# Start-up reordering of the attention and MoE kernel: V and router projections fused over six PSUM banks, weight loads and waits moved, last-block combines delayed

A Trainium2 kernel in raw Bass, reviewed for correctness before it was run.

## The reference

~~~python
import numpy as np
import jax
import jax.numpy as jnp
def _softmax(x, axis=-1):
    return jax.nn.softmax(x, axis=axis)
def _gelu(x):
    return jax.nn.gelu(x, approximate=True)
def _silu(x):
    return jax.nn.silu(x)
def _sigmoid(x):
    return jax.nn.sigmoid(x)
def _layernorm(x, axis=-1, eps=1e-05):
    m = jnp.mean(x, axis=axis, keepdims=True)
    v = jnp.var(x, axis=axis, keepdims=True)
    return (x - m) / jnp.sqrt(v + eps)
def _scatter_add(tgt, idx, src, axis=0):
    return tgt.at[idx].add(src)
def _segment_sum(src, seg, n):
    return jax.ops.segment_sum(src, seg, n)
kernel_name = 'mk_prb_d1_jaxref_r8_31189b'
def setup_inputs(seed: int=0):
    np.random.seed(seed)
    _w = jnp.asarray
    def _L0_attn_setup():
        import jax, jax.numpy as jnp
        import numpy as np
        import math
        D_MODEL = 128
        NUM_HEADS = 16
        HEAD_DIM = D_MODEL // NUM_HEADS
        ROPE_THETA = 10000.0
        def _rope_tables(seq_len, dim, theta=ROPE_THETA):
            inv = 1.0 / theta ** (jnp.arange(0, dim, 2, dtype=jnp.float32) / dim)
            t = jnp.arange(seq_len, dtype=jnp.float32)
            f = jnp.outer(t, inv)
            cos = jnp.repeat(jnp.cos(f), 2, axis=-1)
            sin = jnp.repeat(jnp.sin(f), 2, axis=-1)
            return (cos, sin)
        def _rotate_half(x):
            x1 = x[..., ::2]
            x2 = x[..., 1::2]
            return jnp.stack((-x2, x1), axis=-1).reshape(x.shape)
        key = jax.random.key(seed)
        ks = jax.random.split(key, 5)
        scale = 1.0 / math.sqrt(D_MODEL)
        return {'x': jax.random.normal(ks[0], (2, 256, D_MODEL), dtype=jnp.float32), 'W_Q': jax.random.normal(ks[1], (D_MODEL, D_MODEL), dtype=jnp.float32) * scale, 'W_K': jax.random.normal(ks[2], (D_MODEL, D_MODEL), dtype=jnp.float32) * scale, 'W_V': jax.random.normal(ks[3], (D_MODEL, D_MODEL), dtype=jnp.float32) * scale, 'W_O': jax.random.normal(ks[4], (D_MODEL, D_MODEL), dtype=jnp.float32) * scale}
    _L0_attn_in = _L0_attn_setup()
    def _L0_ffn_setup():
        import jax, jax.numpy as jnp
        import numpy as np
        B, S, H = (2, 256, 128)
        E_ROUTED = 8
        TOP_K = 2
        I = 256
        key = jax.random.key(seed)
        ks = jax.random.split(key, 9)
        s = 0.02
        return {'x': jax.random.normal(ks[0], (B, S, H), dtype=jnp.float32), 'shared_gate': jax.random.normal(ks[1], (I, H), dtype=jnp.float32) * s, 'shared_up': jax.random.normal(ks[2], (I, H), dtype=jnp.float32) * s, 'shared_down': jax.random.normal(ks[3], (H, I), dtype=jnp.float32) * s, 'gate_w': jax.random.normal(ks[4], (E_ROUTED, H, I), dtype=jnp.float32) * s, 'up_w': jax.random.normal(ks[5], (E_ROUTED, H, I), dtype=jnp.float32) * s, 'down_w': jax.random.normal(ks[6], (E_ROUTED, I, H), dtype=jnp.float32) * s, 'router_w': jax.random.normal(ks[7], (E_ROUTED, H), dtype=jnp.float32) * s, 'routing_bias': jnp.zeros((E_ROUTED,), dtype=jnp.float32)}
    _L0_ffn_in = _L0_ffn_setup()
    _d = {'L0_attn_x': _L0_attn_in['x'], 'L0_attn_W_Q': _L0_attn_in['W_Q'], 'L0_attn_W_K': _L0_attn_in['W_K'], 'L0_attn_W_V': _L0_attn_in['W_V'], 'L0_attn_W_O': _L0_attn_in['W_O'], 'L0_ffn_shared_gate': _L0_ffn_in['shared_gate'], 'L0_ffn_shared_up': _L0_ffn_in['shared_up'], 'L0_ffn_shared_down': _L0_ffn_in['shared_down'], 'L0_ffn_gate_w': _L0_ffn_in['gate_w'], 'L0_ffn_up_w': _L0_ffn_in['up_w'], 'L0_ffn_down_w': _L0_ffn_in['down_w'], 'L0_ffn_router_w': _L0_ffn_in['router_w'], 'L0_ffn_routing_bias': _L0_ffn_in['routing_bias']}
    _x0 = _d['L0_attn_x']
    _d['L0_attn_x'] = jax.random.normal(jax.random.fold_in(jax.random.key(seed), 1), (8, 256, 128), dtype=_x0.dtype)
    del _x0
    return _d
def reference(L0_attn_x, L0_attn_W_Q, L0_attn_W_K, L0_attn_W_V, L0_attn_W_O, L0_ffn_shared_gate, L0_ffn_shared_up, L0_ffn_shared_down, L0_ffn_gate_w, L0_ffn_up_w, L0_ffn_down_w, L0_ffn_router_w, L0_ffn_routing_bias):
    def _L0_attn_ref(x, W_Q, W_K, W_V, W_O):
        import jax, jax.numpy as jnp
        import numpy as np
        import math
        D_MODEL = 128
        NUM_HEADS = 16
        HEAD_DIM = D_MODEL // NUM_HEADS
        ROPE_THETA = 10000.0
        def _rope_tables(seq_len, dim, theta=ROPE_THETA):
            inv = 1.0 / theta ** (jnp.arange(0, dim, 2, dtype=jnp.float32) / dim)
            t = jnp.arange(seq_len, dtype=jnp.float32)
            f = jnp.outer(t, inv)
            cos = jnp.repeat(jnp.cos(f), 2, axis=-1)
            sin = jnp.repeat(jnp.sin(f), 2, axis=-1)
            return (cos, sin)
        def _rotate_half(x):
            x1 = x[..., ::2]
            x2 = x[..., 1::2]
            return jnp.stack((-x2, x1), axis=-1).reshape(x.shape)
        B, L, _ = x.shape
        def proj(W):
            return jnp.einsum('bld,ed->ble', x, W).reshape(B, L, NUM_HEADS, HEAD_DIM).transpose(0, 2, 1, 3)
        q, k, v = (proj(W_Q), proj(W_K), proj(W_V))
        cos, sin = _rope_tables(L, HEAD_DIM)
        cos = cos[None, None].astype(x.dtype)
        sin = sin[None, None].astype(x.dtype)
        q = q * cos + _rotate_half(q) * sin
        k = k * cos + _rotate_half(k) * sin
        scores = jnp.einsum('bhqd,bhkd->bhqk', q, k) / math.sqrt(HEAD_DIM)
        attn = jax.nn.softmax(scores, axis=-1)
        ctx = jnp.einsum('bhqk,bhkd->bhqd', attn, v)
        ctx = ctx.transpose(0, 2, 1, 3).reshape(B, L, D_MODEL)
        return jnp.einsum('bld,ed->ble', ctx, W_O)
    def _L0_ffn_ref(x, shared_gate, shared_up, shared_down, gate_w, up_w, down_w, router_w, routing_bias):
        import jax, jax.numpy as jnp
        import numpy as np
        B, S, H = (2, 256, 128)
        E_ROUTED = 8
        TOP_K = 2
        I = 256
        b, s, h = x.shape
        shared = jnp.einsum('bsi,hi->bsh', jax.nn.silu(jnp.einsum('bsh,ih->bsi', x, shared_gate)) * jnp.einsum('bsh,ih->bsi', x, shared_up), shared_down)
        logits = jnp.einsum('bsh,eh->bse', x, router_w) + routing_bias
        probs = jax.nn.sigmoid(logits)
        scores, indices = jax.lax.top_k(probs, TOP_K)
        scores = scores / jnp.sum(scores, axis=-1, keepdims=True)
        t = b * s
        xf = x.reshape(t, h)
        idx = indices.reshape(t, TOP_K)
        sc = scores.reshape(t, TOP_K)
        w = jnp.zeros((t, E_ROUTED), dtype=x.dtype)
        w = w.at[jnp.arange(t)[:, None], idx].add(sc)
        g = jax.nn.silu(jnp.einsum('th,ehi->tei', xf, gate_w))
        u = jnp.einsum('th,ehi->tei', xf, up_w)
        combined = jnp.einsum('tei,eih,te->th', g * u, down_w, w)
        return shared + combined.reshape(b, s, h)
    x = L0_attn_x
    xn = _layernorm(x, axis=-1)
    x = x + _L0_attn_ref(xn, L0_attn_W_Q, L0_attn_W_K, L0_attn_W_V, L0_attn_W_O) + _L0_ffn_ref(xn, L0_ffn_shared_gate, L0_ffn_shared_up, L0_ffn_shared_down, L0_ffn_gate_w, L0_ffn_up_w, L0_ffn_down_w, L0_ffn_router_w, L0_ffn_routing_bias)
    return x
_drawn_inputs = setup_inputs
def setup_inputs(seed=0):
    import zlib
    import numpy as np
    out = dict(_drawn_inputs(seed))
    spreads = {'L0_ffn_routing_bias': (0.0, 0.8)}
    factors = {'L0_ffn_shared_gate': 6.531,
     'L0_ffn_shared_up': 6.215,
     'L0_ffn_shared_down': 6.148,
     'L0_ffn_gate_w': 8.0,
     'L0_ffn_up_w': 8.0,
     'L0_ffn_down_w': 8.0,
     'L0_ffn_router_w': 8.0}
    for name, (base, spread) in spreads.items():
        noise = np.random.default_rng([zlib.crc32(name.encode()), seed]).standard_normal(out[name].shape)
        drawn = base * np.exp(spread * noise) if base else spread * noise
        out[name] = jnp.asarray(drawn.astype(out[name].dtype))
    for name, factor in factors.items():
        out[name] = (out[name] * factor).astype(out[name].dtype)
    return out
~~~

## The kernel before

This version passed the check below.

Parts that the change does not touch are left out, as marked.

~~~python
import concourse.bass as bass
from concourse import mybir
from contextlib import ExitStack
def attention_moe_kernel(nc, x, w_proj, w_gu, w_dn, r_bias, rope, pick, shapes, out, xs, ys):
    fp32 = mybir.dt.float32
    fr = mybir.dt.float32r
    i32 = mybir.dt.int32
    ALU = mybir.AluOpType
    ACT = mybir.ActivationFunctionType
    AX = mybir.AxisListType
    TOK, D = x.shape
    NE = 8
    NX = NE + 1
    BLK = 512
    NB = TOK // BLK
    T = TOK // 128
    TB = BLK // 128
    SEQ = 256
    HEADS, HD = 16, 8
    SCALE = HD ** -0.5
    EPS = 1e-5
    PV, PO, PR = 512, 640, 768
    WP = w_proj.shape[1]
    TERMS = 3 * HD
    TERMS_MAX = TERMS + 2
    NT = 40
    BATCHES = [0, 4, 4, 2]
    assert sum(BATCHES) * 4 == NT and NT * 128 == xs.shape[0]
    PER = BATCHES[1]
    with ExitStack() as ctx:
        def sb(name, shape, dt=fp32):
            return ctx.enter_context(nc.sbuf_tensor(name, shape, dt))
        def sem(name):
            return ctx.enter_context(nc.semaphore(name))
        xr = sb("xr", [128, T, 128])
        xh = sb("xh", [128, TOK], fr)
        xl = sb("xl", [128, TOK], fr)
        wp_h = sb("wp_h", [128, WP], fr)
# ... lines 39 to 96 left out
        sc = ctx.enter_context(nc.psum_tensor("sc", [128, 4, 512], fp32))
        gu_p = ctx.enter_context(nc.psum_tensor("gu_p", [128, 2, 512], fp32))
        acc = ctx.enter_context(nc.psum_tensor("acc", [128, 512], fp32))
        misc = ctx.enter_context(nc.psum_tensor("misc", [128, 512], fp32))
# ... lines 101 to 126 left out
        ys_v = ys.rearrange("(i p) d -> p i d", p=128)
        def tok(n):
            return bass.ds(n * BLK, BLK)
        def after(eng, sem_, count):
# ... lines 131 to 138 left out
        def rows_bank(b):
            return gu_p[:, 1, :] if b == 0 else acc[:, :]
        def first_step(n):
            return 16 if tiles(n) == 0 else 4 if late(n) else 0
        def late(n):
            return isinstance(n, int) and n == NB - 1
        def shared_step(n, u):
            if late(n):
                return 16 if u == 0 else None
            return (16, 18)[u]
        def shared_banks(n, u):
            return (acc[:, :], misc[:, :]) if u == 1 and not late(n) else (gu_p[:, 0, :], gu_p[:, 1, :])
        def context_bank(n, hb):
            return misc if late(n) or hb % 2 else acc
        def stored(eng, it, b):
            eng.wait_ge(y_st[b % 2], (batch0(it) // 2 + b // 2 + 1) * 16 if isinstance(it, int) else (it - 1) * 8 * PER + (b // 2 + 1) * 16)
        block = ctx.enter_context(nc.Block())
        @block.sync
        def _(sp):
            for j in range(4):
                sp.dma_start(xr[:, 4 * j:4 * j + 4, :], x_v[:, 4 * j:4 * j + 4, :]).then_inc(ld_x[j], 16)
                if j == 0:
                    sp.dma_start(cst[:, :], shapes).then_inc(ld_c, 16)
            sp.dma_start(rbias[:, :], r_bias.rearrange("(a e) -> a e", a=1).to_broadcast([128, NE])).then_inc(ld_rb, 16)
            sp.dma_start(rope_t[:, :, :], rope).then_inc(ld_rope, 16)
            sp.wait_ge(zero_ok, 1)
            sp.dma_start(xs_v, mx[:, :].rearrange("p (a d) -> p a d", a=1).to_broadcast([128, NT, 128])).then_inc(xs0, 16)
            sp.dma_start(dn[:, :], w_dn).then_inc(ld_dn, 16)
            def load_rows(q, b):
                sp.dma_start(xs_t[:, b % 2, :, :], xs_v[:, bass.ds(q * 4, 4), :]).then_inc(ld_xs[b % 2], 16)
            def store_rows(q, b):
                sp.wait_ge(ty_ok, q + 1)
                sp.dma_start(ys_v[:, bass.ds(q * 4, 4), :], yb[:, b % 2, :].rearrange("p (j d) -> p j d", j=4)).then_inc(y_st[b % 2], 16)
            def maxima_rows(it, half):
                sp.wait_ge(nmh_ok, it * 2 + half + 1)
                sp.wait_ge(nml_ok, it * 2 + half + 1)
                for hb in (2 * half, 2 * half + 1):
                    for k, part in enumerate((nmh, nml)):
                        sp.dma_start(qst.bitcast(fp32)[TERMS + k:TERMS + k + 97:32, hb, :],
                                     part.bitcast(fp32)[16 * hb:16 * hb + 16, :]).then_inc(mrow[half], 16)
            def body(it, last):
                n = tiles(it) // 4
                for b in range(2, n):
                    sp.wait_ge(tx_ok, batch0(it) + b - 1)
                    load_rows(batch0(it) + b, b)
                if n > 2:
# ... lines 185 to 189 left out
                if not last:
                    if isinstance(it, int):
                        sp.wait_ge(sent, 16 * 2 * T)
                    for b in range(2):
                        load_rows(batch0(it + 1) + b, b)
# ... lines 195 to 198 left out
            for n in range(NB):
                sp.wait_ge(sum_ok, n + 1)
                sp.dma_start(out_v[:, n * TB:n * TB + TB, :], xr[:, n * TB:n * TB + TB, :]).then_inc(st_out, 16)
            sp.wait_ge(st_out, 16 * NB)
        @block.gpsimd
        def _(pool):
            def rope_sum(n, w):
                pool.wait_ge(rope_ok, n * 2 + w + 1)
                pool.tensor_tensor(rot[w][0], *rot[w], ALU.add).then_inc(qk_ok, 1)
            def low_part(n, w):
                pool.wait_ge(vh_ok, n * 2 + w + 1)
                pool.tensor_tensor(vl[:, w, :], rot[w][0], vh.bitcast(fp32)[:, w, :], ALU.subtract).then_inc(vl_ok, 1)
            def values(n):
                after(pool, pv_ok, n * 4)
                pool.tensor_copy(v_aug[:, :, :, 0:HD], v_all[:, bass.ds(n * TB, TB), :].rearrange("p t (h d) -> p t h d", d=HD)).then_inc(vaug_ok, 1)
            pool.memset(mx[:, :], 0.0).then_inc(zero_ok, 1)
            pool.memset(one[:, :], 1.0).then_inc(one_ok, 1)
            pool.memset(v_aug[:, :, :, :], 1.0).then_inc(vone_ok, 1)
            pool.wait_ge(wph_ok, 1)
            pool.tensor_tensor(wp_l[:, :], wp_raw, wp_h.bitcast(fp32)[:, :], ALU.subtract).then_inc(wpl_ok, 1)
            for e in range(NX):
                pool.wait_ge(guh_ok, e + 1)
                cols = slice(512 * e, 512 * e + 512)
                pool.tensor_tensor(gu_l[:, cols], gu_raw[:, cols], gu_h.bitcast(fp32)[:, cols], ALU.subtract).then_inc(gul_ok, 1)
                if e in (4, 6):
                    rope_sum(0, e // 2 - 2)
                    low_part(0, e // 2 - 2)
            pool.wait_ge(vone_ok, 1)
            pool.wait_ge(vall_ok, 4)
            values(0)
            pool.wait_ge(xs0, 16)
            pool.wait_ge(pos_ok, 1)
            def send(t):
                for s in range(2):
                    pool.indirect_dma_start(out=xs, out_offset=bass.IndirectOffsetOnAxis(ap=pos[:, s, t:t + 1], axis=0),
                                            in_=xn[:, t, :], in_offset=None).then_inc(sent, 16)
            def body(it, last):
                if not last:
                    rope_sum(it + 1, 0)
                    low_part(it + 1, 0)
                    rope_sum(it + 1, 1)
                    low_part(it + 1, 1)
                    if isinstance(it, int):
                        for t in range(13, T):
                            send(t)
# ... lines 244 to 246 left out
            body(0, False)
            with pool.Fori(1, NB - 1) as it:
                body(it, False)
            stored(pool, NB - 1, 0)
            stored(pool, NB - 1, 1)
            for t in range(T):
                for s in range(2):
                    pool.indirect_dma_start(out=y_got[:, s, t, :], out_offset=None, in_=ys,
                                            in_offset=bass.IndirectOffsetOnAxis(ap=pos[:, s, t:t + 1], axis=0)).then_inc(got[t // TB], 16)
        @block.scalar
        def _(act):
            act.dma_start(wp_raw, w_proj).then_inc(ld_wp, 16)
            act.dma_start(sel_raw, pick).then_inc(ld_sel, 16)
            for j in range(3):
                cols = slice(1536 * j, 1536 * j + 1536)
                act.dma_start(gu_raw[:, cols], w_gu[:, cols]).then_inc(ld_gu[j], 16)
            act.wait_ge(ld_wp, 16)
            act.activation(wp_h[:, :], wp_raw, ACT.Copy).then_inc(wph_ok, 1)
            act.wait_ge(ld_sel, 16)
            act.activation(sel[:, :, :], sel_raw, ACT.Copy).then_inc(sel_ok, 1)
            act.wait_ge(var_ok, 1)
            act.activation(sm[:, 1, :], sm[:, 0, :], ACT.Sqrt).then_inc(sd_ok, 1)
            def gate_up_high(e):
                act.wait_ge(ld_gu[e // 3], 16)
                cols = slice(512 * e, 512 * e + 512)
                act.activation(gu_h[:, cols], gu_raw[:, cols], ACT.Copy).then_inc(guh_ok, 1)
            for e in range(3):
                gate_up_high(e)
            for j in range(4):
                act.wait_ge(xt_ok, j + 1)
                act.activation(xh[:, tok(j)], sc[:, j, :], ACT.Copy).then_inc(xh_ok, 1)
            for e in range(3, 5):
                gate_up_high(e)
            def high_part(n, w):
                act.wait_ge(qk_ok, n * 2 + w + 1)
                act.activation(vh[:, w, :], rot[w][0], ACT.Copy).then_inc(vh_ok, 1)
            def q_rows(n, hb):
                act.wait_ge(pick_ok, n * 8 + hb + 1)
                act.activation(qst[:, hb, :], pick_bank(0, hb), ACT.Copy).then_inc(qst_ok, 1)
            def k_rows(n, hb):
                act.wait_ge(pick_ok, n * 8 + 4 + hb + 1)
                act.activation(kst[:, hb, :], pick_bank(1, hb), ACT.Identity, bias=kone).then_inc(kst_a, 1)
            high_part(0, 0)
            act.wait_ge(lg_ok, 1)
            act.activation(rt[:, 1, :], rt[:, 0, :], ACT.Exp, scale=-1.0).then_inc(en_ok, 1)
            gate_up_high(5)
            gate_up_high(6)
            high_part(0, 1)
            for j in range(4):
                act.wait_ge(v_ok, j + 1)
                act.activation(v_all[:, 4 * j:4 * j + 4, :], sc[:, j, :], ACT.Copy).then_inc(vall_ok, 1)
            for hb in range(4):
                q_rows(0, hb)
            for hb in range(2):
                k_rows(0, hb)
            gate_up_high(7)
            gate_up_high(8)
            act.wait_ge(gul_ok, NX)
            def tile_high(it, b):
                q = batch0(it) + b
                act.wait_ge(tx_ok, q + 1)
                if b >= 2:
                    act.wait_ge(tg_ok, (q - 1) * 4)
                act.activation(xth[:, b % 2, :], rows_bank(b), ACT.Copy).then_inc(txh_ok, 1)
            def tile_silu(it, s):
                i = batch0(it) * 4 + s
                act.wait_ge(tg_ok, i + 1)
                if s >= 2:
                    act.wait_ge(th_ok, i - 1)
                act.activation(sg_t[:, s % 2, :], gu_p[:, s % 2, 0:256], ACT.Silu).then_inc(ts_ok, 1)
            def tile_hidden_t(it, s):
                i = batch0(it) * 4 + s
                act.wait_ge(tht_ok, i + 1)
                if s >= 2:
                    act.wait_ge(tdn_ok, i - 1)
                act.activation(htb[:, s % 2, :], acc[:, 0:256], ACT.Copy).then_inc(tt_ok, 1)
            def tile_out(it, b):
                q = batch0(it) + b
# ... lines 325 to 327 left out
                else:
                    act.wait_ge(ct_ok, it * 4)
                act.activation(yb[:, b % 2, :], misc[:, :], ACT.Copy).then_inc(ty_ok, 1)
            def silu(it, u):
                act.wait_ge(g_ok, it * 2 + u + 1)
                act.wait_ge(vl_ok, it * 2 + 2)
                act.activation(sg[:, u, :], shared_banks(it, u)[0], ACT.Silu).then_inc(silu_ok, 1)
            def negate_high(it, half):
                act.wait_ge(mt_ok, it * 2 + half + 1)
                after(act, mrow[half], it * 64)
                rows = slice(32 * half, 32 * half + 32)
                act.activation(nmh[rows, :], sc[rows, 2, 0:128], ACT.Copy, scale=-1.0).then_inc(nmh_ok, 1)
            def body(it, last):
                n = tiles(it)
                for s in range(18):
# ... lines 343 to 347 left out
                    if 1 <= i <= n:
                        tile_hidden_t(it, i - 1)
                    if 5 <= i <= n + 1 and i % 4 == 1:
                        tile_out(it, (i - 5) // 4)
                    if s == 8:
                        negate_high(it, 0)
                    if s == shared_step(it, 0):
                        silu(it, 0)
                    if s == shared_step(it, 1):
                        silu(it, 1)
                negate_high(it, 1)
                if shared_step(it, 1) == 18:
                    silu(it, 1)
                for p in range(16):
                    hb, g = p // 4, p % 4
                    act.wait_ge(b_ok, it * 16 + p + 1)
                    after(act, pv_ok, it * 4 + max(hb - 1, 0))
                    act.activation(pt[:, hb % 2, g, :, :], sc[:, 2 * (p % 2):2 * (p % 2) + 2, :], ACT.Exp, scale=SCALE).then_inc(ex_ok, 1)
                if last:
                    silu(it, 1)
                else:
                    for hb in range(4):
                        q_rows(it + 1, hb)
                    tile_high(it + 1, 0)
                act.wait_ge(cnt2_ok, it + 1)
                act.activation(ch[:, :], misc[:, :], ACT.Copy).then_inc(ch_ok, 1)
                if not last:
                    for hb in range(2):
                        k_rows(it + 1, hb)
                act.wait_ge(down_ok, it + 1)
                after(act, ft_ok, it)
                act.activation(fin, acc[:, :], ACT.Copy).then_inc(f_ok, 1)
            body(0, False)
            with act.Fori(1, NB - 1) as it:
# ... lines 382 to 384 left out
        def _(dve):
# ... lines 386 to 390 left out
            for t in range(T):
                dve.wait_ge(ld_x[t // 4], 16)
                last_st = dve.bn_stats(st[:, t, :], xr[:, t, :])
            link(last_st)
            for t in range(T):
                last_mv = dve.bn_aggr(mv[:, t, :], st[:, t, :])
            link(last_mv)
            dve.tensor_scalar(sm[:, 0, :], mv[:, :, 1], EPS, None, ALU.add).then_inc(var_ok, 1)
            dve.wait_ge(sd_ok, 1)
            link(dve.reciprocal(sm[:, 2, :], sm[:, 1, :]))
            link(dve.tensor_tensor(sm[:, 1, :], sm[:, 2, :], sm[:, 2, :], ALU.mult))
            link(dve.tensor_tensor(sm[:, 3, :], sm[:, 1, :], sm[:, 0, :], ALU.mult))
            link(dve.tensor_scalar(sm[:, 1, :], sm[:, 3, :], -0.5, 1.5, ALU.mult, ALU.add))
            link(dve.tensor_tensor(sm[:, 3, :], sm[:, 1, :], sm[:, 2, :], ALU.mult))
            for t in range(T):
                dve.tensor_scalar(xn[:, t, :], xr[:, t, :], mv[:, t, 0:1], sm[:, 3, t:t + 1], ALU.subtract, ALU.mult).then_inc(xn_ok, 1)
            for j in range(4):
                dve.wait_ge(xh_ok, j + 1)
                dve.tensor_tensor(xl[:, tok(j)], sc[:, j, :], xh.bitcast(fp32)[:, tok(j)], ALU.subtract).then_inc(xl_ok, 1)
            def rotate(n, w):
                dve.wait_ge(proj_ok, n * 2 + w + 1)
                if w == 0:
                    after(dve, vl_ok, n * 2)
                elif not (isinstance(n, int) and n == 0):
                    dve.wait_ge(h_ok, n * 2)
                dve.tensor_tensor(rot[w][0], gu_p[:, 0, :], rope_t[:, 0, :], ALU.mult)
                dve.tensor_tensor(rot[w][1], gu_p[:, 1, :], rope_t[:, 1, :], ALU.mult).then_inc(rope_ok, 1)
            def high_part(n, w):
                dve.wait_ge(qk_ok, n * 2 + w + 1)
                dve.wait_ge(pick_ok, n * 8)
                dve.tensor_copy(vh[:, w, :], rot[w][0]).then_inc(vh_ok, 1)
            def k_rows(n, hb):
                dve.wait_ge(pick_ok, n * 8 + 4 + hb + 1)
                dve.tensor_scalar(kst[:, hb, :], pick_bank(1, hb), kone, None, ALU.add).then_inc(kst_d, 1)
            te = lambda a: a.rearrange("p (t e) -> p t e", t=T)
            et = lambda a: a.rearrange("p (e t) -> p e t", e=NE)
            per_t = lambda a: a.rearrange("p e t -> p t e")
            dve.wait_ge(ld_rope, 16)
            rotate(0, 0)
            dve.wait_ge(rt_ok, 1)
            dve.wait_ge(ld_rb, 16)
            bias_b = rbias[:, :].rearrange("p (a e) -> p a e", a=1).to_broadcast([128, T, NE])
            dve.tensor_tensor(te(rt[:, 0, :]), te(misc[:, 0:128]), bias_b, ALU.add).then_inc(lg_ok, 1)
            rotate(0, 1)
            dve.wait_ge(en_ok, 1)
            link(dve.tensor_scalar(rt[:, 2, :], rt[:, 1, :], 1.0, None, ALU.add))
            link(dve.reciprocal(rt[:, 3, :], rt[:, 2, :]))
            prob = te(rt[:, 3, :])
            for f in range(NE):
                own = prob[:, :, f:f + 1]
                if f > 0:
                    last_c = dve.tensor_tensor(cmp_[:, f, :, 0:f], own.to_broadcast([128, T, f]), prob[:, :, 0:f], ALU.is_gt)
                last_c = dve.tensor_tensor(cmp_[:, f, :, f:NE], own.to_broadcast([128, T, NE - f]), prob[:, :, f:NE], ALU.is_ge)
            link(last_c)
            link(dve.tensor_reduce(te(rt[:, 0, :]), cmp_.rearrange("p f t e -> p t e f"), AX.X, ALU.add))
            dve.tensor_scalar(per_t(et(rt[:, 1, :])), te(rt[:, 0, :]), 2.5, None, ALU.is_lt).then_inc(mask_ok, 1)
            for hb in (2, 3):
                k_rows(0, hb)
# ... lines 449 to 467 left out
            link(dve.tensor_reduce(place[0:1, 512:512 + NT], cmp_t[0:1], AX.X, ALU.add))
            dve.tensor_scalar(tile_e[:, :], place[0:1, 512:512 + NT], float(NE - 1), 1.0, ALU.min, ALU.add).then_inc(te_ok, 1)
            link(dve.tensor_tensor(base_e, end_e, nt_e, ALU.subtract))
            link(dve.scalar_tensor_tensor(out=base_e, in0=base_e, scalar=128.0, in1=n_e, op0=ALU.mult, op1=ALU.add))
# ... lines 472 to 478 left out
            dve.tensor_copy(pos[:, 1, :], small[:, 6, :])
            dve.tensor_tensor(pos[:, 0, :], small[:, 7, :], small[:, 6, :], ALU.subtract).then_inc(pos_ok, 1)
            def token_weights():
                later = small[:, 6, :].rearrange("p (a t) -> p a t", a=1).to_broadcast([128, NE, T])
# ... lines 483 to 490 left out
            def tile_hidden(it, s):
                i = batch0(it) * 4 + s
                dve.wait_ge(ts_ok, i + 1)
                if s >= 2:
                    dve.wait_ge(tht_ok, i - 1)
                dve.tensor_tensor(h_t[:, s % 2, :], gu_p[:, s % 2, 256:512], sg_t[:, s % 2, :], ALU.mult).then_inc(th_ok, 1)
            def hidden(it, u):
                dve.wait_ge(silu_ok, it * 2 + u + 1)
                dve.wait_ge(u_ok, it * 2 + u + 1)
                dve.tensor_tensor(hid[:, u, :], shared_banks(it, u)[1], sg[:, u, :], ALU.mult).then_inc(h_ok, 1)
            def maxima(it, a):
                dve.wait_ge(a_ok, it * 16 + a + 1)
                dve.tensor_reduce(mx[:, 4 * a:4 * a + 4], sc[:, 2 * (a % 2):2 * (a % 2) + 2, :].rearrange("p b (q k) -> p (b q) k", q=2),
                                  AX.X, ALU.max).then_inc(mx_ok, 1)
            def negate_low(it, half):
                dve.wait_ge(nmh_ok, it * 2 + half + 1)
                rows = slice(32 * half, 32 * half + 32)
                dve.scalar_tensor_tensor(out=nml[rows, :], in0=sc[rows, 2, 0:128], scalar=-1.0, in1=nmh.bitcast(fp32)[rows, :],
                                         op0=ALU.mult, op1=ALU.subtract).then_inc(nml_ok, 1)
            def finish(it):
                dve.wait_ge(ft_ok, it + 1)
                mine = xr[:, bass.ds(it * TB, TB), :]
                dve.tensor_tensor(mine, misc[:, :].rearrange("p (t d) -> p t d", t=TB), mine, ALU.add).then_inc(o_ok, 1)
            def body(it, last):
                n = tiles(it)
# ... lines 516 to 533 left out
                hidden(it, 0)
                if not last:
                    hidden(it, 1)
                    rotate(it + 1, 0)
                    high_part(it + 1, 0)
                    rotate(it + 1, 1)
                    high_part(it + 1, 1)
                if n:
                    stored(dve, it, n // 4 - 2)
                    stored(dve, it, n // 4 - 1)
                for hb in range(4):
                    dve.wait_ge(pv_ok, it * 4 + hb + 1)
                    after(dve, ct_ok, it * 4)
                    dve.tensor_copy(cx[:, hb, :], context_bank(it, hb)[:, :]).then_inc(cx_ok, 1)
                    if last and hb > 0:
                        combine(hb - 1)
                if last:
                    hidden(it, 1)
                after(dve, ft_ok, it)
                for t in range(TB):
                    dve.wait_ge(ct_ok, it * 4 + t + 1)
                    by_head = sc[:, t, :].rearrange("p (b g c) -> p b g c", g=4, c=32)
                    dve.reciprocal(rc[:, t, :].rearrange("p (b g) -> p b g", g=4), by_head[:, :, :, HD]).then_inc(rc_ok, 1)
                    dve.wait_ge(rc_ok, it * 4 + t + 1)
                    dve.tensor_tensor(cn[:, t, :].rearrange("p (g b d) -> p b g d", g=4, b=4), by_head[:, :, :, 0:HD],
                                      rc[:, t, :].rearrange("p (b g a) -> p b g a", g=4, a=1).to_broadcast([128, 4, 4, HD]),
                                      ALU.mult).then_inc(cn_ok, 1)
                if not last:
                    tile_low(it + 1, 0)
                dve.wait_ge(ch_ok, it + 1)
                dve.tensor_tensor(cl[:, :], misc[:, :], ch.bitcast(fp32)[:, :], ALU.subtract).then_inc(cl_ok, 1)
                if not last:
                    for hb in (2, 3):
                        k_rows(it + 1, hb)
            def combine(n):
                dve.wait_ge(got[n], 16 * 2 * TB)
                dve.wait_ge(o_ok, n + 1)
                for s in range(2):
                    for t in range(n * TB, n * TB + TB):
                        last_s = dve.scalar_tensor_tensor(out=xr[:, t, :], in0=y_got[:, s, t, :], scalar=w_tok[:, s, t:t + 1],
                                                          in1=xr[:, t, :], op0=ALU.mult, op1=ALU.add)
                    if s == 0:
                        link(last_s)
                last_s.then_inc(sum_ok, 1)
            body(0, False)
            with dve.Fori(1, NB - 1) as it:
                body(it, False)
            body(NB - 1, True)
            finish(NB - 1)
            combine(NB - 1)
        @block.tensor
        def _(pe):
            def three(dst, lhs_h, lhs_l, rhs_h, rhs_l, start=True, stop=True):
                pe.matmul(dst, lhs_h, rhs_h, start=start, stop=False)
                pe.matmul(dst, lhs_h, rhs_l, start=False, stop=False)
                return pe.matmul(dst, lhs_l, rhs_h, start=False, stop=stop)
            def wp(c, n=128):
                return wp_h[:, c:c + n], wp_l[:, c:c + n]
            def project(n, w):
                for s in range(2):
                    last = three(gu_p[:, s, :], *wp((2 * w + s) * 128), xh[:, tok(n)], xl[:, tok(n)])
                last.then_inc(proj_ok, 1)
            def pick_rows(n, w, hb):
                pe.wait_ge(vl_ok, n * 2 + w + 1)
                if w == 0 and hb < 2:
                    pe.wait_ge(rope_ok, n * 2 + 2)
                elif w == 0:
                    pe.wait_ge(qst_ok, n * 4 + hb - 1)
                elif isinstance(n, int) and n == 0:
                    pe.wait_ge(vall_ok, hb + 1)
                else:
                    pe.wait_ge(cn_ok, (n - 1) * 4 + hb + 1)
                dst = pick_bank(w, hb)
                pe.matmul(dst, sel[:, 8 * w + hb, :], vh[:, w, :], start=True, stop=False)
                pe.matmul(dst, sel[:, 8 * w + 4 + hb, :], vl[:, w, :], start=False, stop=True).then_inc(pick_ok, 1)
            pe.wait_ge(ld_c, 16)
            for j in range(4):
                for t in range(4 * j, 4 * j + 4):
                    pe.wait_ge(xn_ok, t + 1)
                    last = pe.transpose(sc[:, j, (t % 4) * 128:(t % 4) * 128 + 128], xn[:, t, :], ident)
                last.then_inc(xt_ok, 1)
            pe.wait_ge(wpl_ok, 1)
            pe.wait_ge(xl_ok, 1)
            project(0, 0)
            for t in range(T):
                pe.wait_ge(xl_ok, t // 4 + 1)
                cols = slice(128 * t, 128 * t + 128)
                last = three(misc[:, NE * t:NE * t + NE], xh[:, cols], xl[:, cols], *wp(PR, NE))
            last.then_inc(rt_ok, 1)
            pe.wait_ge(rope_ok, 1)
            project(0, 1)
            for j in range(4):
                for t in range(4 * j, 4 * j + 4):
                    cols = slice(128 * t, 128 * t + 128)
                    last = three(sc[:, j, (t % 4) * 128:(t % 4) * 128 + 128], xh[:, cols], xl[:, cols], *wp(PV))
                last.then_inc(v_ok, 1)
            pe.wait_ge(mask_ok, 1)
            pe.wait_ge(one_ok, 1)
            pe.matmul(misc[:, 0:128], tri, rt[:, 1, :], start=True, stop=True)
            pe.matmul(misc[:, 128:256], one[:, :], rt[:, 1, :], start=True, stop=True).then_inc(cnt_ok, 1)
            pe.wait_ge(vall_ok, 4)
            pe.wait_ge(sel_ok, 1)
            for w in range(2):
                for hb in range(4):
                    pick_rows(0, w, hb)
            pe.wait_ge(ld_dn, 16)
            pe.wait_ge(gul_ok, NX)
            pe.wait_ge(te_ok, 1)
            pe.wait_ge(pos_ok, 1)
            def gate_up(it, u):
                gate, up = shared_banks(it, u)
                if u == 0 and tiles(it):
                    pe.wait_ge(th_ok, batch0(it) * 4 + tiles(it))
                elif u == 1 and late(it):
                    pe.wait_ge(h_ok, it * 2 + 1)
                elif u == 1 and tiles(it):
                    pe.wait_ge(tt_ok, batch0(it) * 4 + tiles(it))
                three(gate, gu_h[:, u * 128:u * 128 + 128], gu_l[:, u * 128:u * 128 + 128],
                      xh[:, tok(it)], xl[:, tok(it)]).then_inc(g_ok, 1)
                if u == 1 and not late(it):
                    if tiles(it):
                        pe.wait_ge(ty_ok, batch0(it) + tiles(it) // 4)
                    else:
                        pe.wait_ge(pos_ok, 1)
                o = 256 + u * 128
                three(up, gu_h[:, o:o + 128], gu_l[:, o:o + 128],
                      xh[:, tok(it)], xl[:, tok(it)]).then_inc(u_ok, 1)
            def down(it, u):
                pe.wait_ge(h_ok, it * 2 + u + 1)
                pe.matmul(acc[:, :], dn[:, u * 128:u * 128 + 128], hid[:, u, :], start=(u == 0), stop=False)
            def tile_rows(it, b):
                q = batch0(it) + b
                pe.wait_ge(ld_xs[b % 2], (q // 2 + 1) * 16 if isinstance(it, int) else (it - 1) * 8 * PER + (b // 2 + 1) * 16)
                if b == 0:
                    pe.wait_ge(qst_ok, it * 4 + 4)
# ... lines 669 to 676 left out
            def tile_gate_up(it, s):
# ... lines 678 to 686 left out
                three(gu_p[:, s % 2, :], xth[:, b % 2, j * 128:j * 128 + 128], xtl[:, b % 2, j * 128:j * 128 + 128],
                      gu_h[:, cols], gu_l[:, cols]).then_inc(tg_ok, 1)
            def tile_turn(it, s):
                i = batch0(it) * 4 + s
# ... lines 691 to 768 left out
            def turn_maxima(it, half):
                pe.wait_ge(mx_ok, it * 16 + 8 * half + 8)
                pe.transpose(sc[:, 2, 0:128], mx[:, :], ident).then_inc(mt_ok, 1)
            def finish(it):
                pe.wait_ge(f_ok, it + 1)
# ... lines 774 to 776 left out
            def body(it, last_block):
                n = tiles(it)
                for s in range(18):
                    i = s - first_step(it)
                    if 0 <= i < n - 4 and i % 4 == 3:
                        tile_rows(it, i // 4 + 1)
                    if 0 <= i < n:
                        tile_gate_up(it, i)
                    if s < 16:
                        scores(it, s)
                    if s == 0 and n:
                        finish(it - 1)
                    if s == 8:
                        turn_maxima(it, 0)
                    if 1 <= i <= n:
                        tile_turn(it, i - 1)
                    if 2 <= i <= n + 1:
                        tile_down(it, i - 2)
                    if s == shared_step(it, 0):
                        gate_up(it, 0)
                    if s == shared_step(it, 1):
                        gate_up(it, 1)
                turn_maxima(it, 1)
                if shared_step(it, 1) == 18:
                    gate_up(it, 1)
                for p in range(16):
                    scores_t(it, p)
                    if p == 1:
                        if last_block:
                            gate_up(it, 1)
                        else:
                            pe.wait_ge(h_ok, it * 2 + 1)
                            project(it + 1, 0)
                    if p == 3:
                        if last_block:
                            down(it, 0)
                        else:
                            pe.wait_ge(rope_ok, (it + 1) * 2 + 1)
                            project(it + 1, 1)
                    if p >= 4:
# ... lines 817 to 844 left out
                pe.wait_ge(cl_ok, it + 1)
                three(acc[:, :], *wp(PO), ch[:, :], cl[:, :], start=False).then_inc(down_ok, 1)
            body(0, False)
            with pe.Fori(1, NB - 1) as it:
# ... lines 849 to 851 left out
def _rope_tables():
# ... lines 853 to 858 left out
    for e in range(128):
        i = (e % hd) // 2
        table[e, 0] = np.tile(cos[:, i], 2)
        table[e, 1] = np.tile(sin[:, i], 2) * (1.0 if e % 2 else -1.0)
    return table
def _row_picks():
# ... lines 865 to 867 left out
    for kind, terms in enumerate(parts):
        for hb in range(4):
            for g in range(4):
                for d in range(8):
                    for j in terms:
                        pick[8 * (4 * g + hb) + d, kind, hb, 32 * g + 8 * j + d] = 1.0
    ones = np.zeros((128, 1), np.float32)
    for g in range(4):
        ones[32 * g + 24:32 * g + 26] = 1.0
    return pick.reshape(128, 16, 128), ones
def kernel(**inputs):
    import numpy as np
    import concourse.bacc as _bacc
    from concourse import mybir as _mybir
    from concourse.bass_utils import run_bass_kernel_spmd as _run
    g = {k.replace("L0_attn_", "").replace("L0_ffn_", ""): np.asarray(v) for k, v in inputs.items()}
    swap = np.arange(128).reshape(64, 2)[:, ::-1].reshape(-1)
    w_proj = np.concatenate([g["W_Q"].T, g["W_Q"][swap].T, g["W_K"].T, g["W_K"][swap].T, g["W_V"].T, g["W_O"].T,
                             g["router_w"].T], axis=1)
    gate = np.concatenate([g["shared_gate"].T[None], g["gate_w"]], axis=0)
    up = np.concatenate([g["shared_up"].T[None], g["up_w"]], axis=0)
    w_gu = np.concatenate([gate, up], axis=2).transpose(1, 0, 2).reshape(128, -1)
    down = np.concatenate([g["shared_down"].T[None], g["down_w"]], axis=0)
    w_dn = down.reshape(9, 2, 128, 128).transpose(2, 0, 1, 3).reshape(128, -1)
    pick, ones = _row_picks()
    arrays = {
        "in_x": g["x"].reshape(2048, 128), "in_w_proj": w_proj, "in_w_gu": w_gu, "in_w_dn": w_dn,
        "in_r_bias": g["routing_bias"], "in_rope": _rope_tables(), "in_pick": pick,
        "in_shapes": np.concatenate([np.eye(128), np.triu(np.ones((128, 128)), 1), ones,
                                     np.tile(128.0 * np.arange(16), (128, 1)),
                                     np.tile(np.arange(40.0), (128, 1))], axis=1).astype(np.float32),
    }
    arrays = {n: np.ascontiguousarray(a) for n, a in arrays.items()}
    nc = _bacc.Bacc("TRN2", target_bir_lowering=False, num_devices=1)
    args = [nc.dram_tensor(n, a.shape, _mybir.dt.from_np(a.dtype), kind="ExternalInput").ap() for n, a in arrays.items()]
    out = nc.dram_tensor("out_0", (2048, 128), _mybir.dt.float32, kind="ExternalOutput").ap()
    xs, ys = (nc.dram_tensor(n, (40 * 128, 128), _mybir.dt.float32).ap() for n in ("sorted_rows", "sorted_results"))
# ... lines 905 to 908 left out
~~~

## The change

The change shortens the serial prologue before the first attention block. Router columns sit next to `W_V`, so one 136-column product per token tile yields both V and logits, spread over the four `sc` banks and the two `gu_p` banks. The first K projection goes to `acc` and `misc` so that it need not wait for Q's rotation. Gate/up loads move to the sync queue behind `x`, row picks no longer wait for the routing mask, and the waits for expert weights and placement move to their first use. In the last block the combines start later, so that gathered rows have time to arrive.

~~~diff
--- before.py
+++ after.py
@@ -18,9 +18,10 @@
     SEQ = 256
     HEADS, HD = 16, 8
     SCALE = HD ** -0.5
     EPS = 1e-5
-    PV, PO, PR = 512, 640, 768
+    PV, PO = 512, 648
+    VR = 128 + NE
     WP = w_proj.shape[1]
     TERMS = 3 * HD
     TERMS_MAX = TERMS + 2
     NT = 40
@@ -149,8 +150,15 @@
         def shared_banks(n, u):
             return (acc[:, :], misc[:, :]) if u == 1 and not late(n) else (gu_p[:, 0, :], gu_p[:, 1, :])
         def context_bank(n, hb):
             return misc if late(n) or hb % 2 else acc
+        vr_banks = [sc[:, 0, :], sc[:, 1, :], sc[:, 2, :], sc[:, 3, :], gu_p[:, 0, :], gu_p[:, 1, :]]
+        vr_tiles = [range(3 * j, min(3 * j + 3, T)) for j in range(6)]
+        def vr(j, c0, c1):
+            n = len(vr_tiles[j])
+            return vr_banks[j][:, 0:n * VR].rearrange("p (t c) -> p t c", c=VR)[:, :, c0:c1]
+        def proj_banks(n, w):
+            return (acc[:, :], misc[:, :]) if w == 1 and isinstance(n, int) and n == 0 else (gu_p[:, 0, :], gu_p[:, 1, :])
         def stored(eng, it, b):
             eng.wait_ge(y_st[b % 2], (batch0(it) // 2 + b // 2 + 1) * 16 if isinstance(it, int) else (it - 1) * 8 * PER + (b // 2 + 1) * 16)
         block = ctx.enter_context(nc.Block())
         @block.sync
@@ -160,8 +168,12 @@
                 if j == 0:
                     sp.dma_start(cst[:, :], shapes).then_inc(ld_c, 16)
             sp.dma_start(rbias[:, :], r_bias.rearrange("(a e) -> a e", a=1).to_broadcast([128, NE])).then_inc(ld_rb, 16)
             sp.dma_start(rope_t[:, :, :], rope).then_inc(ld_rope, 16)
+            sp.wait_ge(ld_x[3], 16)
+            for j in range(3):
+                cols = slice(1536 * j, 1536 * j + 1536)
+                sp.dma_start(gu_raw[:, cols], w_gu[:, cols]).then_inc(ld_gu[j], 16)
             sp.wait_ge(zero_ok, 1)
             sp.dma_start(xs_v, mx[:, :].rearrange("p (a d) -> p a d", a=1).to_broadcast([128, NT, 128])).then_inc(xs0, 16)
             sp.dma_start(dn[:, :], w_dn).then_inc(ld_dn, 16)
             def load_rows(q, b):
@@ -215,17 +227,20 @@
             pool.memset(one[:, :], 1.0).then_inc(one_ok, 1)
             pool.memset(v_aug[:, :, :, :], 1.0).then_inc(vone_ok, 1)
             pool.wait_ge(wph_ok, 1)
             pool.tensor_tensor(wp_l[:, :], wp_raw, wp_h.bitcast(fp32)[:, :], ALU.subtract).then_inc(wpl_ok, 1)
-            for e in range(NX):
+            def gate_up_low(e):
                 pool.wait_ge(guh_ok, e + 1)
                 cols = slice(512 * e, 512 * e + 512)
                 pool.tensor_tensor(gu_l[:, cols], gu_raw[:, cols], gu_h.bitcast(fp32)[:, cols], ALU.subtract).then_inc(gul_ok, 1)
-                if e in (4, 6):
-                    rope_sum(0, e // 2 - 2)
-                    low_part(0, e // 2 - 2)
+            gate_up_low(0)
+            for w in range(2):
+                rope_sum(0, w)
+                low_part(0, w)
+            for e in range(1, NX):
+                gate_up_low(e)
             pool.wait_ge(vone_ok, 1)
-            pool.wait_ge(vall_ok, 4)
+            pool.wait_ge(vall_ok, 6)
             values(0)
             pool.wait_ge(xs0, 16)
             pool.wait_ge(pos_ok, 1)
             def send(t):
@@ -256,11 +271,8 @@
         @block.scalar
         def _(act):
             act.dma_start(wp_raw, w_proj).then_inc(ld_wp, 16)
             act.dma_start(sel_raw, pick).then_inc(ld_sel, 16)
-            for j in range(3):
-                cols = slice(1536 * j, 1536 * j + 1536)
-                act.dma_start(gu_raw[:, cols], w_gu[:, cols]).then_inc(ld_gu[j], 16)
             act.wait_ge(ld_wp, 16)
             act.activation(wp_h[:, :], wp_raw, ACT.Copy).then_inc(wph_ok, 1)
             act.wait_ge(ld_sel, 16)
             act.activation(sel[:, :, :], sel_raw, ACT.Copy).then_inc(sel_ok, 1)
@@ -269,15 +281,13 @@
             def gate_up_high(e):
                 act.wait_ge(ld_gu[e // 3], 16)
                 cols = slice(512 * e, 512 * e + 512)
                 act.activation(gu_h[:, cols], gu_raw[:, cols], ACT.Copy).then_inc(guh_ok, 1)
-            for e in range(3):
-                gate_up_high(e)
             for j in range(4):
                 act.wait_ge(xt_ok, j + 1)
                 act.activation(xh[:, tok(j)], sc[:, j, :], ACT.Copy).then_inc(xh_ok, 1)
-            for e in range(3, 5):
-                gate_up_high(e)
+            gate_up_high(0)
+            gate_up_high(1)
             def high_part(n, w):
                 act.wait_ge(qk_ok, n * 2 + w + 1)
                 act.activation(vh[:, w, :], rot[w][0], ACT.Copy).then_inc(vh_ok, 1)
             def q_rows(n, hb):
@@ -286,23 +296,21 @@
             def k_rows(n, hb):
                 act.wait_ge(pick_ok, n * 8 + 4 + hb + 1)
                 act.activation(kst[:, hb, :], pick_bank(1, hb), ACT.Identity, bias=kone).then_inc(kst_a, 1)
             high_part(0, 0)
-            act.wait_ge(lg_ok, 1)
+            gate_up_high(2)
+            gate_up_high(3)
+            high_part(0, 1)
+            for j in range(6):
+                act.wait_ge(lg_ok, j + 1)
+                act.activation(v_all[:, 3 * j:3 * j + len(vr_tiles[j]), :], vr(j, 0, 128), ACT.Copy).then_inc(vall_ok, 1)
+                if j < 5:
+                    gate_up_high(4 + j)
             act.activation(rt[:, 1, :], rt[:, 0, :], ACT.Exp, scale=-1.0).then_inc(en_ok, 1)
-            gate_up_high(5)
-            gate_up_high(6)
-            high_part(0, 1)
-            for j in range(4):
-                act.wait_ge(v_ok, j + 1)
-                act.activation(v_all[:, 4 * j:4 * j + 4, :], sc[:, j, :], ACT.Copy).then_inc(vall_ok, 1)
             for hb in range(4):
                 q_rows(0, hb)
             for hb in range(2):
                 k_rows(0, hb)
-            gate_up_high(7)
-            gate_up_high(8)
-            act.wait_ge(gul_ok, NX)
             def tile_high(it, b):
                 q = batch0(it) + b
                 act.wait_ge(tx_ok, q + 1)
                 if b >= 2:
@@ -357,8 +365,10 @@
                         silu(it, 1)
                 negate_high(it, 1)
                 if shared_step(it, 1) == 18:
                     silu(it, 1)
+                if isinstance(it, int) and it == 0:
+                    act.wait_ge(gul_ok, NX)
                 for p in range(16):
                     hb, g = p // 4, p % 4
                     act.wait_ge(b_ok, it * 16 + p + 1)
                     after(act, pv_ok, it * 4 + max(hb - 1, 0))
@@ -412,10 +422,11 @@
                 if w == 0:
                     after(dve, vl_ok, n * 2)
                 elif not (isinstance(n, int) and n == 0):
                     dve.wait_ge(h_ok, n * 2)
-                dve.tensor_tensor(rot[w][0], gu_p[:, 0, :], rope_t[:, 0, :], ALU.mult)
-                dve.tensor_tensor(rot[w][1], gu_p[:, 1, :], rope_t[:, 1, :], ALU.mult).then_inc(rope_ok, 1)
+                plain, swapped = proj_banks(n, w)
+                dve.tensor_tensor(rot[w][0], plain, rope_t[:, 0, :], ALU.mult)
+                dve.tensor_tensor(rot[w][1], swapped, rope_t[:, 1, :], ALU.mult).then_inc(rope_ok, 1)
             def high_part(n, w):
                 dve.wait_ge(qk_ok, n * 2 + w + 1)
                 dve.wait_ge(pick_ok, n * 8)
                 dve.tensor_copy(vh[:, w, :], rot[w][0]).then_inc(vh_ok, 1)
@@ -426,13 +437,14 @@
             et = lambda a: a.rearrange("p (e t) -> p e t", e=NE)
             per_t = lambda a: a.rearrange("p e t -> p t e")
             dve.wait_ge(ld_rope, 16)
             rotate(0, 0)
-            dve.wait_ge(rt_ok, 1)
+            rotate(0, 1)
             dve.wait_ge(ld_rb, 16)
-            bias_b = rbias[:, :].rearrange("p (a e) -> p a e", a=1).to_broadcast([128, T, NE])
-            dve.tensor_tensor(te(rt[:, 0, :]), te(misc[:, 0:128]), bias_b, ALU.add).then_inc(lg_ok, 1)
-            rotate(0, 1)
+            for j, tt in enumerate(vr_tiles):
+                dve.wait_ge(v_ok, j + 1)
+                bias_b = rbias[:, :].rearrange("p (a e) -> p a e", a=1).to_broadcast([128, len(tt), NE])
+                dve.tensor_tensor(te(rt[:, 0, :])[:, tt[0]:tt[0] + len(tt), :], vr(j, 128, VR), bias_b, ALU.add).then_inc(lg_ok, 1)
             dve.wait_ge(en_ok, 1)
             link(dve.tensor_scalar(rt[:, 2, :], rt[:, 1, :], 1.0, None, ALU.add))
             link(dve.reciprocal(rt[:, 3, :], rt[:, 2, :]))
             prob = te(rt[:, 3, :])
@@ -544,10 +556,10 @@
                 for hb in range(4):
                     dve.wait_ge(pv_ok, it * 4 + hb + 1)
                     after(dve, ct_ok, it * 4)
                     dve.tensor_copy(cx[:, hb, :], context_bank(it, hb)[:, :]).then_inc(cx_ok, 1)
-                    if last and hb > 0:
-                        combine(hb - 1)
+                    if last and hb >= 2:
+                        combine(hb - 2)
                 if last:
                     hidden(it, 1)
                 after(dve, ft_ok, it)
                 for t in range(TB):
@@ -561,9 +573,11 @@
                 if not last:
                     tile_low(it + 1, 0)
                 dve.wait_ge(ch_ok, it + 1)
                 dve.tensor_tensor(cl[:, :], misc[:, :], ch.bitcast(fp32)[:, :], ALU.subtract).then_inc(cl_ok, 1)
-                if not last:
+                if last:
+                    combine(NB - 2)
+                else:
                     for hb in (2, 3):
                         k_rows(it + 1, hb)
             def combine(n):
                 dve.wait_ge(got[n], 16 * 2 * TB)
@@ -589,18 +603,21 @@
                 return pe.matmul(dst, lhs_l, rhs_h, start=False, stop=stop)
             def wp(c, n=128):
                 return wp_h[:, c:c + n], wp_l[:, c:c + n]
             def project(n, w):
-                for s in range(2):
-                    last = three(gu_p[:, s, :], *wp((2 * w + s) * 128), xh[:, tok(n)], xl[:, tok(n)])
+                for s, bank in enumerate(proj_banks(n, w)):
+                    last = three(bank, *wp((2 * w + s) * 128), xh[:, tok(n)], xl[:, tok(n)])
                 last.then_inc(proj_ok, 1)
             def pick_rows(n, w, hb):
                 pe.wait_ge(vl_ok, n * 2 + w + 1)
-                if w == 0 and hb < 2:
+                first = isinstance(n, int) and n == 0
+                if w == 0 and hb < 2 and first:
+                    pe.wait_ge(vall_ok, 5 + hb)
+                elif w == 0 and hb < 2:
                     pe.wait_ge(rope_ok, n * 2 + 2)
                 elif w == 0:
                     pe.wait_ge(qst_ok, n * 4 + hb - 1)
-                elif isinstance(n, int) and n == 0:
+                elif first:
                     pe.wait_ge(vall_ok, hb + 1)
                 else:
                     pe.wait_ge(cn_ok, (n - 1) * 4 + hb + 1)
                 dst = pick_bank(w, hb)
@@ -614,33 +631,26 @@
                 last.then_inc(xt_ok, 1)
             pe.wait_ge(wpl_ok, 1)
             pe.wait_ge(xl_ok, 1)
             project(0, 0)
-            for t in range(T):
-                pe.wait_ge(xl_ok, t // 4 + 1)
-                cols = slice(128 * t, 128 * t + 128)
-                last = three(misc[:, NE * t:NE * t + NE], xh[:, cols], xl[:, cols], *wp(PR, NE))
-            last.then_inc(rt_ok, 1)
-            pe.wait_ge(rope_ok, 1)
             project(0, 1)
-            for j in range(4):
-                for t in range(4 * j, 4 * j + 4):
+            for j, tt in enumerate(vr_tiles):
+                if j < 4:
+                    pe.wait_ge(xl_ok, 4)
+                else:
+                    pe.wait_ge(rope_ok, 1)
+                for k, t in enumerate(tt):
                     cols = slice(128 * t, 128 * t + 128)
-                    last = three(sc[:, j, (t % 4) * 128:(t % 4) * 128 + 128], xh[:, cols], xl[:, cols], *wp(PV))
+                    last = three(vr_banks[j][:, k * VR:k * VR + VR], xh[:, cols], xl[:, cols], *wp(PV, VR))
                 last.then_inc(v_ok, 1)
+            pe.wait_ge(sel_ok, 1)
+            for w in range(2):
+                for hb in range(4):
+                    pick_rows(0, w, hb)
             pe.wait_ge(mask_ok, 1)
             pe.wait_ge(one_ok, 1)
             pe.matmul(misc[:, 0:128], tri, rt[:, 1, :], start=True, stop=True)
             pe.matmul(misc[:, 128:256], one[:, :], rt[:, 1, :], start=True, stop=True).then_inc(cnt_ok, 1)
-            pe.wait_ge(vall_ok, 4)
-            pe.wait_ge(sel_ok, 1)
-            for w in range(2):
-                for hb in range(4):
-                    pick_rows(0, w, hb)
-            pe.wait_ge(ld_dn, 16)
-            pe.wait_ge(gul_ok, NX)
-            pe.wait_ge(te_ok, 1)
-            pe.wait_ge(pos_ok, 1)
             def gate_up(it, u):
                 gate, up = shared_banks(it, u)
                 if u == 0 and tiles(it):
                     pe.wait_ge(th_ok, batch0(it) * 4 + tiles(it))
@@ -791,8 +801,13 @@
                     if 1 <= i <= n:
                         tile_turn(it, i - 1)
                     if 2 <= i <= n + 1:
                         tile_down(it, i - 2)
+                    if s == 15 and isinstance(it, int) and it == 0:
+                        pe.wait_ge(ld_dn, 16)
+                        pe.wait_ge(gul_ok, NX)
+                        pe.wait_ge(te_ok, 1)
+                        pe.wait_ge(pos_ok, 1)
                     if s == shared_step(it, 0):
                         gate_up(it, 0)
                     if s == shared_step(it, 1):
                         gate_up(it, 1)
@@ -881,10 +896,10 @@
     from concourse import mybir as _mybir
     from concourse.bass_utils import run_bass_kernel_spmd as _run
     g = {k.replace("L0_attn_", "").replace("L0_ffn_", ""): np.asarray(v) for k, v in inputs.items()}
     swap = np.arange(128).reshape(64, 2)[:, ::-1].reshape(-1)
-    w_proj = np.concatenate([g["W_Q"].T, g["W_Q"][swap].T, g["W_K"].T, g["W_K"][swap].T, g["W_V"].T, g["W_O"].T,
-                             g["router_w"].T], axis=1)
+    w_proj = np.concatenate([g["W_Q"].T, g["W_Q"][swap].T, g["W_K"].T, g["W_K"][swap].T, g["W_V"].T,
+                             g["router_w"].T, g["W_O"].T], axis=1)
     gate = np.concatenate([g["shared_gate"].T[None], g["gate_w"]], axis=0)
     up = np.concatenate([g["shared_up"].T[None], g["up_w"]], axis=0)
     w_gu = np.concatenate([gate, up], axis=2).transpose(1, 0, 2).reshape(128, -1)
     down = np.concatenate([g["shared_down"].T[None], g["down_w"]], axis=0)
~~~

## The check

The check is the build for the chip, then a run in the instruction-level simulator with its race detector on. The run must end, and the outputs must be finite and agree with the reference within bounds. The ways it can end:

A. it passes
B. a data race: two accesses to the same memory (SBUF, PSUM or DRAM) that nothing orders, a PSUM bank conflict among them
C. a semaphore race: a wait that different increments can meet, or an increment or clear that is not ordered with a wait and can change what the wait sees
D. deadlock or hang: instructions wait on each other for ever, whether the build finds the cycle, the simulator stops, or the run times out
E. NaN or inf turns up in an output or on the way
F. wrong values: finite, but they differ from the reference by more than the check allows
G. a read of memory that was never written or still holds another tile's data, or an access out of bounds
H. the build refuses the kernel: no space, an operand or instruction that the hardware rules do not allow, or a check of the builder such as low-precision accumulation
I. the chip stops the program with an error

## The review, before the run

**Layout.** `w_proj` is now Q, Q-swap, K, K-swap (0:512), V (512:640), router (640:648), `W_O` (648:776). `PV=512`, `VR=136` and `PO=648` match. Three tiles per bank take 408 of 512 columns. Bank 5 holds tile 15 alone. `vr_tiles` covers 0..15 once, so `v_all` and `rt[:, 0, :]` are fully written. Each tile's three-term group closes before the next `start=True` in its bank, so no open partial sum loses its written-bits.

**`sc` 0–3.** The transposes are read by ACT, then DVE. PE waits `xl_ok` 4, and DVE had waited `xh_ok`, so both reads are done.

**`gu_p` as banks 4 and 5.** PE waits `rope_ok` 1, which follows DVE's reads in `rotate(0, 0)`.

**`acc`, `misc`.** `project(0, 1)` is their first use, and `rotate(0, 1)` reads them. The count products into `misc` wait `mask_ok`, later in DVE order. `gate_up(0, 1)` into `acc` comes after the `vl_ok` 2 wait in `pick_rows`, which implies `rope_ok` 2. Blocks after 0 keep `gu_p`, because `proj_banks` tests for integer zero.

**DVE and ACT on one bank.** DVE reads logits and increments `lg_ok`. ACT waits `lg_ok` `j + 1` before copying V from that bank, so the reads never overlap. `pick_rows` waits `vall_ok` 5 and 6 for the two `gu_p` banks and `hb + 1` for the `sc` banks. Both counts cover both readers.

**Counts.** `v_ok`, `lg_ok` and `vall_ok` each reach 6, and `values(0)` waits 6. Exp follows `lg_ok` 6. `gate_up_high` runs 0,1 / 2,3 / 4..8, so `guh_ok` rises in expert order as Pool expects.

**Deadlock.**
- ACT `high_part(0, 0)` needs Pool's `qk_ok` 1. Pool needs only `wph_ok` 1, `guh_ok` 1 and `rope_ok` 1, all produced earlier.
- `low_part(0, 1)` needs `vh_ok` 2, which ACT reaches after experts 2 and 3; these need only DMA.
- DVE `k_rows(0, 2)` needs `pick_ok` 7. PE reaches it through `qst_ok` 2, and ACT produces that after Exp without needing the mask.
- The counts then wait for a mask already issued. No cycle.

**Moved waits.** `gu_l` is first read by `gate_up(0, 0)` at step 16, and PE waits `gul_ok` at step 15. `dn`, `te_ok` and `pos_ok` are also first needed later, since block 0 has no routed tiles. ACT's `gul_ok` wait stands before the first `pt` write, which fits `gu_raw` living inside `pt`. Before that point ACT's body writes only `nmh` and `sg`. `silu` keeps its own `vl_ok` wait.

**Scores starting sooner.** They need `kst_a`, `kst_d` and `qst_ok`. Later blocks never had the placement waits in front of them, so the unseen `scores` code must already wait for these itself.

**Combine.** The order stays 0, 1, 2, 3, matching `sum_ok` and the stores. `o_ok` 3 comes from `finish(2)` earlier in the last body, and `got` does not depend on this DVE work.

**Least trusted place.** The `xs0` DMA reads `mx` as its zero source, and `maxima(0, 0)` overwrites `mx`. The only visible wait on `xs0` is Pool's. PE's old `ld_dn` wait before block 0 stood behind the same sync queue and now comes at step 15. If only queue order plus `ld_dn` covered `mx`, this is a race. The Trainium skill's DMA page says same-queue DMAs are ordered by the completion semaphore, and the old version passed, so a real `xs0` wait likely stood in the omitted lines; if so, that wait still stands.

A second doubt is the unseen home of `cmp_`: `qst` writes no longer follow `mask_ok`. Placement scratch already overlapped `qst` and `kst` writes in the old version, which argues against that sharing.

**Numerics.** The same three-term products are used for every value. Nothing is narrowed.

Chances: A 77, B 12, C 2, D 3, E 1, F 2, G 1, H 2, I 0.

Forecast: A

## The result

The version passed the check.

## Which parts matter

Each of these was run through the same check:

- the change without its part at lines 278 to 361 (from `for e in range(3, 5):`) of the kernel before: read memory that it had not written, or went out of bounds ("RuntimeError: Attempt to read data for sbuf tensor gu_h (id: 11) accessed memory that's uninitialized")
- the change without its part at lines 416 to 549 (from `dve.tensor_tensor(rot[w][0], gu_p[:, 0, :], rope_t[:, 0, :], ALU.mult)`) of the kernel before: deadlocked ("DeadlockException: Deadlock detected! / simulate(): machine quiescent with 31 timeline(s) still parked — deadlock: /   core 0 I-1142: parked on SemWait { wait: SyncWait { sync_type: semaphore, id: 132, ant_name: Some("rt_ok"), wait_mode: sem_ge_imm, wait_value: Some(1), wait_reg: None }, receive_overhead_ns: 11 }")

## Why

As far as the lines shown go, the change holds because each V/router bank has a wait that covers its new readers, and `acc` and `misc` have no earlier use to wait for.

**`gu_p` as V/router banks 4 and 5.** PE first writes Q there in `project(0, 0)`, and DVE reads it in `rotate(0, 0)`. PE's `pe.wait_ge(rope_ok, 1)` for `j >= 4` follows that read. On the way out, DVE reads the logits and raises `lg_ok`. ACT waits `act.wait_ge(lg_ok, j + 1)` before it copies V and raises `vall_ok`. Then `pe.wait_ge(vall_ok, 5 + hb)` releases banks 4 and 5 after both readers. The two readers of one bank never overlap. Keeping the old `rope_ok` 2 wait there would not have covered the V and logit reads. That slip is not run.

**`acc` and `misc` for the first K projection.** `project(0, 1)` needs no bank release, because nothing shown uses these banks earlier. The count products into `misc` wait `mask_ok`, which DVE raises after `rotate(0, 1)` has read the bank. `proj_banks` keeps this to integer block 0.

**Layout.** `PV, PO = 512, 648` and `VR = 128 + NE` agree with the new order of `w_proj`. Three tiles take 408 of 512 columns. Each tile's three products finish before the next `start=True` in that bank.

**Producer and consumer order of the expert weights.** `guh_ok` counts increments and does not name an expert. Pool's `gate_up_low(e)` is right only if ACT runs experts 0, 1, 2 and so on. The new ACT order 0,1 / 2,3 / 4..8 keeps that.

The run without lines 278 to 361 shows the dependence. In that mix the old `for e in range(3):` is gone and the first call left on ACT is `gate_up_high(3)`. Its increment meets Pool's wait for count 1, and Pool reads columns 0:512 of `gu_h`, which nothing wrote. The tool reports a read of uninitialized `gu_h`. The message names no columns; the link to expert 0 is counted from the code.

**Logits.** The new DVE loop waits `v_ok` six times in place of `rt_ok`. In the run without lines 416 to 549, DVE in code order does `rotate(0, 0)` and then `dve.wait_ge(rt_ok, 1)`. PE in code order does `project(0, 0)`, `project(0, 1)` and the V/router loop, and nowhere raises `rt_ok`. The waiter has no producer, and the tool shows an instruction parked on `rt_ok`. This is a missing increment, not a cycle.

**Start-up cycle.** Of the expert splits, Pool now does only `gate_up_low(0)` before `rope_sum(0, 0)`, and ACT does `gate_up_high(0)` before `high_part(0, 0)`. Neither waits on the other's later work. Later `k_rows(0, 2)` on DVE needs `pick_ok` 7, and PE's picks no longer need the mask.

**Moved waits.** The PE waits at `s == 15` precede `gate_up(0, 0)` at step 16. ACT's `gul_ok` wait precedes the first `pt` write. Block 0 has no routed tiles, since `BATCHES[0]` is 0.

**Not settled.** What orders the `xs0` read of `mx` before `maxima` overwrites it stands in no line shown; the pass says only that the race detector accepted it. The same goes for where `gu_raw` and `cmp_` live, and for which banks `pick_bank` returns. No run isolates the moved waits, the `combine` order or the `vall_ok` counts.

## On a chip

Resting on the Trainium skill's page "ScalarE: Activation LUTs" and the code: the chip evaluates `Exp` from a table with its own error, and the routing compares values derived from it, so near-tied experts could rank differently from the reference. Whether the new prologue is faster on a chip is shown by nothing here.

## The review in hindsight

The forecast of a pass was right. The deciding step was pairing each V/router bank with both of its readers: "ACT waits `lg_ok` `j + 1` before copying V from that bank", then "`pick_rows` waits `vall_ok` 5 and 6 for the two `gu_p` banks". That closes the bank conflict and, if `pick_bank` returns the banks those waits name, the early overwrite.

The line "so `guh_ok` rises in expert order as Pool expects" also named the right property: the first run with a part left out breaks exactly that order and reads unwritten `gu_h`. Checking that `v_ok`, `lg_ok` and `vall_ok` each reach 6 covers the new path. The review did not say that the wait on `rt_ok`, which deadlocked the second run, is gone along with its increment.

There is one small gap. The review says the `gate_up_high` calls "need only DMA" without tracing the sync engine, where the loads now stand behind `sp.wait_ge(ld_x[3], 16)`. That wait is met by a DMA that the same engine issued earlier, so it is harmless, but the step was not shown.

The doubts about `mx` and `cmp_` were fair, since their ordering and placement lie in lines left out. They were argued from the old version having passed, not closed by a line.

## What to carry to other kernels

When a prologue is reordered, check that every counting semaphore still rises in the order its consumers assume: a count of 1 says that something finished, not which item. When a producer is merged away, find every wait on its semaphore, because a wait with no increment left hangs. When a PSUM bank is borrowed for a product with two readers on different engines, order those reads against each other and make the next writer wait for the later one; the Trainium skill's page "PSUM — Partial Sum Buffer" counts even two reads of one bank and quadrant by different engines at the same time as a collision.
